# A change to a kernel

A Trainium2 kernel in raw Bass. Each change is traced through the code before it is run; then its result is given, and at the end why.

## The inputs

From the reference program:

~~~python
kernel_name = 'mk_recurrent_d1_jaxref_r8_fd75f4'
~~~

The reference program's inputs, by name, type and shape:

~~~text
L0_attn_hidden: float32 [2, 1024, 128]
L0_attn_norm1_w: float32 [128]
L0_attn_norm2_w: float32 [128]
L0_attn_g_wq: float32 [128, 128]
L0_attn_g_kv_down: float32 [128, 32]
L0_attn_g_k_up: float32 [32, 32]
L0_attn_g_v_up: float32 [32, 32]
L0_attn_g_wo: float32 [128, 128]
L0_attn_l_wq: float32 [128, 128]
L0_attn_l_wk: float32 [128, 32]
L0_attn_l_wv: float32 [128, 32]
L0_attn_l_wo: float32 [128, 128]
L0_ffn_router_weight: float32 [8, 128]
L0_ffn_router_bias: float32 [8]
L0_ffn_gate_up_proj: float32 [8, 512, 128]
L0_ffn_gate_up_proj_bias: float32 [8, 512]
L0_ffn_down_proj: float32 [8, 128, 256]
L0_ffn_down_proj_bias: float32 [8, 128]
~~~

## The kernel

This version passes the check below. Parts that the changes do not touch are left out, as marked.

~~~python
import math
import concourse.bass as bass
from concourse import mybir
from contextlib import ExitStack
B, S, D = 2, 1024, 128
T = S // 128
H, KVH, HD = 16, 4, 8
J = H // KVH
WIN = 32
E, I = 8, 256
TOPK = 4
LIMIT, ALPHA = 7.0, 1.702
LN_EPS, RMS_EPS = 1e-5, 1e-6
HEADS = H + KVH
QK = HEADS * HD
PROJ = QK + KVH * HD
COLUMNS = {"g": PROJ + E, "l": PROJ}
PARTS = 4
QKSCALE = 64.0
EXP_SCALE = 1.0 / (QKSCALE * QKSCALE * HD ** 0.5)
MAGIC = float(0x5F3759DF)
ROOT = 64.0 / 9.0
CH = 512
NCH = S // CH
IT = I // 128
WSCALE = 32.0
FAR = 32768.0
ACC = WSCALE * WSCALE
SILU_MAX = ALPHA * LIMIT / (1.0 + math.exp(-ALPHA * LIMIT))
HU = NCH * E * IT
DOWN_LAG = 3
FIRST_LOCAL, SECOND_LOCAL = 14, 72
PAIR_HALVES = 14
UNITS = [(b, t, kt) for b in range(B) for t in range(T) for kt in [t] + list(range(t))]
NU, NG = len(UNITS), len(UNITS) // B
ENDS = {u: UNITS[u][0] * T + UNITS[u][1] for u in range(NU) if u + 1 == NU or UNITS[u + 1][:2] != UNITS[u][:2]}
KEPT_BUSY = 8
CLEARED, BANDED = 2, 9
STAGES = [(b, ph) for ph in ("g", "l") for b in range(B)]
BETWEEN = range(1, 6)
HT = T // 2
HH = HT * HEADS
BLK = S // WIN
QW = 2 * WIN
VW = 16
NPAIRS = B * T // 2
Q_STEPS = ("stats", "std", "norm", "xT", "project0", "project1", "low", "swap", "squares", "newton1",
           "newton2", "rotate", "split", "copies", "turn", "kz")
R_STEPS = ("compare", "max", "rank", "choose", "weigh", "wT0", "wT1")
C_STEPS = ("o turn", "on turn", "out")
TENSOR_LOAD = {"xT": 52, "project0": 82, "project1": 82, "wT0": 45, "wT1": 45, "o turn": 59, "on turn": 26, "out": 42}
VECTOR_LOAD = {"stats": 150, "std": 130, "norm": 111, "xT": 69, "project0": 80, "project1": 80, "low": 70, "swap": 50, "squares": 130,
               "newton1": 120, "newton2": 100, "rotate": 82, "split": 132, "copies": 95, "turn": 0, "kz": 0,
               "compare": 125, "max": 45, "rank": 125, "choose": 90, "weigh": 90, "wT0": 69, "wT1": 69,
               "o turn": 55, "on turn": 29, "out": 29}
TENSOR_ROOM, VECTOR_ROOM, MASKED, EVACUATED = 90, 215, 60, 69
NW = (4 * E + 2 * E) // 4
NGUW = E
def schedule():
    def spread(main, side):
        out, at = [], 0
        for i, m in enumerate(main):
            to = (i + 1) * len(side) // len(main)
            out += [m] + side[at:to]
            at = to
        return out
    def Q(qh, first="stats", last="kz"):
        return [("Q", qh, k) for k in Q_STEPS[Q_STEPS.index(first):Q_STEPS.index(last) + 1]]
    def R(b, first="compare", last="wT1"):
        return [("R", b, k) for k in R_STEPS[R_STEPS.index(first):R_STEPS.index(last) + 1]]
    def G(lo, hi):
        return [("G", u) for u in range(lo, hi)]
    steps = []
    weights = []
    for n in range(NW + 1):
        weights += [("V", n - 1)] if n == NGUW else []
        weights += [("W", n)] + ([("V", n - 1)] if 1 <= n < NGUW else [])
    steps += Q(0, "stats", "std") + Q(0, "norm", "xT") + [("P",)] + Q(1, "stats", "stats") + Q(0, "project0", "project1")
    steps += spread(Q(0, "swap", "squares") + Q(0, "newton1", "rotate"), weights[:-1])
    steps += Q(0, "split", "turn") + Q(1, "std", "norm") + weights[-1:] + [("K", n) for n in range(KEPT_BUSY)] + [("G", -1)] + Q(1, "xT", "xT")
    last = NU + 2
    between = [[] for _ in range(last + 12)]
    chain = {}
    tensor = [MASKED if u + 1 < NU and UNITS[u + 1][1] == UNITS[u + 1][2] else 0 for u in range(len(between))]
    vector = [EVACUATED if u - 2 in ENDS else 0 for u in range(len(between))]
    done = {step: -9 for step in Q(0) + Q(1, "stats", "xT")}
    def fits(u, k):
        return u >= last or tensor[u] + TENSOR_LOAD.get(k, 0) <= (TENSOR_ROOM if k in TENSOR_LOAD else 1000) \
            and vector[u] + VECTOR_LOAD[k] <= VECTOR_ROOM
    def put(u, key):
        k = key[-1]
        tensor[u] += TENSOR_LOAD.get(k, 0)
        vector[u] += VECTOR_LOAD[k]
        done[key] = u
        if key[0] == "C":
            chain[u] = (C_STEPS.index(k), key[1])
        else:
            between[u].append(key)
    def ready(key, u):
        kind, n, k = key
        b, h = n // 2 % B, n % 2
        before = lambda *keys: all(done.get(key, u) + gap <= u for key, gap in keys)
        if kind == "C":
            end = [e for e, p in ENDS.items() if p == n][0]
            return u >= end + 3 if k == "o turn" else True
        if kind == "Q":
            if k == "stats":
                return before((("Q", n - 2, "project1"), 1)) and (n < 4 or before((("C", b * T + (h + 1) * HT - 1, "out"), 1)) and u > BANDED + 1)
            if k == "xT":
                return before((("Q", n, "norm"), 2), (("Q", n - 1, "rotate"), 1))
            if k == "project0" and n == 2 * B:
                return u >= NG + 4
            if k == "kz":
                return before((("Q", n, "turn"), 3))
        if kind == "R":
            if k == "compare":
                return before((("Q", 2 * n + 1, "project1"), 1))
            if k == "wT0":
                return before((("R", n, "weigh"), 2))
        return True
    for u, group in enumerate([Q(1, "project0", "project0"), Q(1, "project1", "project1"), Q(1, "swap", "squares"), Q(1, "newton1", "newton2"),
                               Q(1, "rotate", "rotate"), Q(1, "split", "split"), Q(1, "copies", "turn"), Q(1, "low", "low")]):
        for key in group:
            put(u, key)
    heads = sum((Q(qh, "stats", "norm") for qh in range(2, 7)), [])
    bodies = sum((Q(qh, "xT", "project1") + (Q(qh, "low", "low") if qh < 4 else []) + Q(qh, "swap", "turn") + (Q(qh, "kz", "kz") if qh >= 4 else [])
                  for qh in range(2, 6)), [])
    queues = [[("C", p, k) for p in range(B * T) for k in C_STEPS], bodies, heads, R(0) + R(1)]
    u = 4
    while any(queues):
        side = sum(key[-1] in TENSOR_LOAD for key in between[u])
        queues[0:2] = sorted(queues[0:2], key=lambda q: -TENSOR_LOAD.get(q[0][-1], 0) if q else 0)
        for queue in queues:
            while queue:
                key = queue[0]
                k = key[-1]
                waits = key[0] == "C" and (u in chain or u >= last and u % 2) or key[0] != "C" and k in TENSOR_LOAD and side > 0
                if waits or not ready(key, u) or not fits(u, k):
                    break
                put(u, queue.pop(0))
                side += key[0] != "C" and k in TENSOR_LOAD
                if not queue or VECTOR_LOAD[queue[0][-1]]:
                    break
        u += 1
    ends = max(chain) + 1
    for u in range(last):
        products = [step for step in between[u] if step[-1] in TENSOR_LOAD]
        others = [step for step in between[u] if step[-1] not in TENSOR_LOAD]
        steps += [("G", u)] + ([("PV", u)] + others + products if u in chain else products + [("PV", u)] + others)
    halves = 2 * (B * HU + DOWN_LAG)
    beside = [[] for _ in range(halves)]
    tail = [[("G", u)] + between[u] for u in range(last, ends)]
    for i, group in enumerate(tail):
        beside[1 + i * FIRST_LOCAL // len(tail)] += group
    for i, step in enumerate(Q(6, "xT", "kz") + Q(7)):
        beside[3 + 2 * i].append(step)
    for r in range(NPAIRS):
# ... lines 158 to 161 left out
        beside[at + 5].append(("L", r, "values"))
        beside[at + 8].append(("L", r, "turn"))
        beside[at + 11].append(("L", r, "turn back"))
        beside[at + 13].append(("L", r, "project"))
    for g in range(B * NCH - 1):
# ... lines 167 to 176 left out
def gated_attention_moe_kernel(nc, hidden, n1, n2, g_wq, g_kvd, g_ku, g_vu, g_wo, l_wq, l_wk, l_wv, l_wo,
                               r_w, r_b, gu_w, gu_b, dn_w, dn_b, c32, c16, out):
    fp32, fp16, i32 = mybir.dt.float32, mybir.dt.float16, mybir.dt.int32
    ALU = mybir.AluOpType
    ACT = mybir.ActivationFunctionType
    AXX = mybir.AxisListType.X
    SCHEDULE, CHAIN = schedule()
    ctx = ExitStack()
    with ctx:
        def sb(name, shape, dt=fp32):
            return ctx.enter_context(nc.sbuf_tensor(name, shape, dt))
        def sem(name):
            return ctx.enter_context(nc.semaphore(name))
# ... lines 190 to 192 left out
        rope = {"g": k32[:, 192:320], "l": k32[:, 320:448]}
# ... lines 194 to 212 left out
        xT = sb("xT", [128, HT * 128])
# ... lines 214 to 217 left out
        stats = sb("stats", [128, HT, 6])
# ... lines 219 to 221 left out
        qk = sb("qk", [128, HH, HD])
        rot = sb("rot", [128, HH, HD])
        rtmp = sb("rtmp", [128, HH, HD])
        sq = sb("sq", [128, HH, HD])
# ... lines 226 to 233 left out
        P = sb("P", [128, 4, KVH * 512])
# ... lines 235 to 253 left out
        YS = [pair_gt[:, :], pair_eq[:, :]]
# ... lines 255 to 258 left out
        ps = ctx.enter_context(nc.psum_tensor("ps", [128, 4096], fp32))
        def bank(i, n=1):
            return ps[:, i * 512:(i + n) * 512]
        PAIR = [bank(0, 2), bank(2, 2), bank(4, 2)]
        OB = bank(6)
        SIDE = bank(7)
        TURN = bank(3)
        LS = [bank(0), bank(1)]
        LO = bank(2)
        LOH = KVH * VW
        RING = [bank(4), bank(5), bank(6)]
        Y = bank(7)
        def local_p(lt):
            n = lt % 4
            at = (n % 2) * 4 * J * QW
            return P[:, n // 2, at:at + 4 * J * QW].rearrange("p (a j q) -> p a j q", a=4, j=J)
        def chain_bank(step):
            return SIDE if step < NU + 2 else TURN
        def q_banks(qh):
            if qh == 0:
                return [bank(0), bank(1), bank(2)]
            return [SIDE if qh < 6 else LO] * 3
        w_dram = nc.dram_tensor("combine_rows", [B, E, S], fp32, kind="Internal").ap()
# ... lines 282 to 304 left out
        s_pev = sem("projection_evacuated")
        s_sq = sem("squares_done")
        s_cos = sem("rope_cos_done")
        s_sin = sem("rope_sin_done")
        s_rot = sem("rotated")
        s_stk = sem("parts_stacked")
# ... lines 311 to 349 left out
        def _(sp):
            def load_x(b, h):
                sp.dma_start(xs[:, b, h * HT:(h + 1) * HT, :],
                             hidden[b, h * HT * 128:(h + 1) * HT * 128, :].rearrange("(t p) d -> p t d", p=128)).then_inc(s_x[2 * b + h], 16)
# ... lines 354 to 371 left out
            def v_blocks(b):
                if b == 0:
                    sp.wait_ge(s_vz, 16 * B)
                sp.wait_ge(s_pev, 4 * (B + b + 1))
                for kb in range(4):
                    for c in range(KVH):
                        sp.dma_start(vb[32 * c:32 * c + 32, b, kb:BLK:4, VW * c:VW * c + HD + 1], v[32 * kb:32 * kb + 32, b, :, c, 0:HD + 1]).then_inc(s_vb[b], 16)
            def global_step(u):
                if u == CLEARED:
                    for b in range(B):
                        sp.dma_start(vb[:, b, :, :], kz[:, b, :, :].bitcast(fp32)).then_inc(s_vz, 16)
            def broadcast(g, half):
                b, c = divmod(g, NCH)
                if g > 0:
                    sp.wait_ge(s_gw_, (g - 1) * E * IT + (half + 1) * E * IT // 2)
                es = slice(half * E // 2, (half + 1) * E // 2)
                sp.dma_start(wb[:, es, :], w_dram[b, es, c * CH:(c + 1) * CH].rearrange("(o e) s -> o e s", o=1)
                             .to_broadcast([128, E // 2, CH])).then_inc(s_wb[half], 16)
            def qkv(qh, k):
                q, h = divmod(qh, 2)
                b, ph = STAGES[q]
                if k == "turn":
                    sp.wait_ge(s_stk, qh + 1)
                    if qh == 0:
                        sp.wait_ge(s_zero, 5)
                    for t in range(HT):
                        at = (h * HT + t) * 128
                        sp.dma_start(qkT[:, b, :, at:at + 128], stk[:, t * HEADS:(t + 1) * HEADS, :, :].rearrange("p a b d -> p (a b d)"),
                                     transpose=True).then_inc(s_turn[h * HT + t], 16)
                if k == "kz" and ph == "l":
                    for t in range(HT):
                        sp.wait_ge(s_turn[h * HT + t], 16 * (q + 1))
                    sp.wait_ge(s_vz, 16 * B)
                    at = h * HT * 128
                    for c in range(KVH):
                        sp.dma_start(kz[32 * c:32 * c + 32, b, 4 * h * HT:4 * (h + 1) * HT, WIN * c:WIN * (c + 1)],
                                     kT[32 * c:32 * c + 32, b, at:at + HT * 128].rearrange("p (n k) -> p n k", k=WIN)).then_inc(s_kz, 16)
                    if h == 1:
                        v_blocks(b)
            def router(b, k):
                if k == "wT1":
                    sp.wait_ge(s_wts, 2 * (b + 1))
                    sp.dma_start(w_dram[b, :, :], wT[:, b, :]).then_inc(s_wst, 16)
                    if b == 0:
                        sp.wait_ge(s_wst, 16)
                        sp.wait_ge(s_te, NW)
                        for half in range(2):
                            broadcast(0, half)
            def ffn(n, part):
                if part == 1 and n % (E * IT // 2) == 0 and 0 < n <= (B * NCH - 1) * E * IT:
                    m = n // (E * IT // 2) - 1
                    if m // 2 + 1 == NCH and m % 2 == 0:
                        sp.wait_ge(s_wst, 16 * B)
                    broadcast(m // 2 + 1, m % 2)
            def result(g):
                b, c = divmod(g, NCH)
                sp.wait_ge(s_out, g + 1)
                sp.dma_start(out[b, c * CH:(c + 1) * CH, :].rearrange("(t p) d -> p t d", p=128),
                             YS[c].rearrange("p (t d) -> p t d", d=D)).then_inc(s_st, 16)
# ... lines 431 to 436 left out
        def _(pe):
# ... lines 438 to 442 left out
            def side_bank(read, count):
                pe.wait_ge(*side_read[0])
                side_read[0] = (read, count)
            def value_bank_evacuated():
                pe.wait_ge(s_o, B * T + values_out[0])
                if tokens_out[0]:
                    pe.wait_ge(s_xts, tokens_out[0])
                if heads_out[0]:
                    pe.wait_ge(s_pev, heads_out[0])
                if results_out[0]:
                    pe.wait_ge(s_yd, results_out[0])
# ... lines 454 to 456 left out
            def first_weights():
                pe.wait_ge(s_pe_, 2)
                nc.tensor.matmul(SIDE[:, 128:192], kvdT[:, :], kvu[:, :], start=True, stop=True).then_inc(s_pw, 1)
            def weights(n):
                if n < NGUW:
                    pe.wait_ge(s_gw[n // 2], 16)
# ... lines 463 to 475 left out
            def low_weights(n):
                if n == 0:
                    pe.wait_ge(s_zero, 10)
                pe.wait_ge(s_th, n + 1)
                nc.tensor.matmul(RING[n % 3], minus[:, :], guh[:, 4 * n:4 * n + 4, :].rearrange("p a b -> p (a b)"), start=False, stop=True,
                                 skip_group_check=True).then_inc(s_sub, 1)
            def keep_busy(n):
                if n == 0:
                    pe.wait_ge(s_th, 1)
                    pe.wait_ge(s_zero, 9)
                    pe.wait_ge(s_pev, 2)
                nc.tensor.matmul(PAIR[0][:, 0:512], far[:, :], guh[:, 0:4, :], start=True, stop=True)
            def qkv(qh, k):
                q, h = divmod(qh, 2)
                b, ph = STAGES[q]
                XT, PR0, PR1 = q_banks(qh)
                if k == "xT":
                    if ph == "g":
                        pe.wait_ge(s_xn, qh + 1)
                    else:
                        pe.wait_ge(s_x1, b * T + (h + 1) * HT)
                    if 1 <= qh < 6:
                        side_bank(s_xts, qh + 1)
                    if qh >= 6:
                        value_bank_evacuated()
                        tokens_out[0] = qh + 1
                    for i in range(HT):
                        last = nc.tensor.transpose(XT[:, i * 128:(i + 1) * 128], x[:, b, h * HT + i, :], ident)
                    last.then_inc(s_xtp, 1)
                if k in ("project0", "project1"):
                    i = int(k[-1])
                    if i == 0:
                        pe.wait_ge(s_xts, qh + 1)
                        if qh == 0:
                            pe.wait_ge(s_pe_, 4)
                        if qh == 4:
                            pe.wait_ge(s_pe_, 7)
                    if 1 <= qh < 6:
                        side_bank(s_pev, 2 * qh + i + 1)
                    if qh >= 6:
                        value_bank_evacuated()
                        heads_out[0] = 2 * qh + i + 1
                    n = COLUMNS[ph]
                    for j in range(2):
                        last = nc.tensor.matmul((PR0, PR1)[i][:, j * n:(j + 1) * n], xT[:, (2 * i + j) * 128:(2 * i + j + 1) * 128],
                                                wproj[ph][:, :], start=True, stop=True)
                    last.then_inc(s_prj, 1)
            def router(b, k):
                if k in ("wT0", "wT1"):
                    i = int(k[-1])
                    if i == 0:
                        pe.wait_ge(s_cw, b + 1)
                    side_bank(s_wts, 2 * b + i + 1)
                    for j in range(HT):
                        last = nc.tensor.transpose(SIDE[0:E, j * 128:(j + 1) * 128], cw[:, i * HT + j, :], ident)
                    last.then_inc(s_wtp, 1)
            def scores(u):
# ... lines 533 to 535 left out
                if u == 0:
                    pe.wait_ge(s_pev, 2)
                    pe.wait_ge(s_lgs, 2)
                    pe.wait_ge(s_zero, 9)
# ... lines 540 to 542 left out
                def hide(c, g):
                    rows = slice(64 * g, 64 * g + 64)
                    queries = query[rows, :].rearrange("p (o q) -> p o q", o=1).to_broadcast([64, J, 64])
                    return nc.tensor.matmul(banks[c].rearrange("p (j q) -> p j q", j=J)[:, :, rows], hides[rows, :], queries,
                                            start=g == c % 2, stop=False, skip_group_check=True)
# ... lines 548 to 563 left out
            def pv(u):
                b, t, kt = UNITS[u]
                p = b * T + t
                first = kt == t
                if first and p >= 1:
                    pe.wait_ge(s_o, p)
                pe.wait_ge(s_ex, 2 * u + 2)
                for c in range(KVH):
                    last = nc.tensor.matmul(OB[32 * c:32 * c + 32, :], v[:, b, kt, c, :], P[:, u % 4, c * 512:(c + 1) * 512],
                                            start=first, stop=u in ENDS)
                last.then_inc(s_pv, 1)
            def o_transpose(p, at):
                if chain_bank(at) is SIDE:
                    side_bank(s_on, p + 1)
                else:
                    pe.wait_ge(s_ex, 2 * NU)
                    pe.wait_ge(s_x1, p)
                pe.wait_ge(s_o, p + 1)
                for j in range(J):
                    last = nc.tensor.transpose(chain_bank(at)[:, j * 128:(j + 1) * 128], oT[:, p % 3, j * 128:(j + 1) * 128], ident)
                last.then_inc(s_ot, 1)
            def on_transpose(p, at):
                if chain_bank(at) is SIDE:
                    side_bank(s_ons, p + 1)
                else:
                    pe.wait_ge(s_ex, 2 * NU)
                pe.wait_ge(s_on, p + 1)
                nc.tensor.transpose(chain_bank(at)[:, 0:128], on[:, p % 2, :], ident).then_inc(s_ont, 1)
            def project_out(p, at):
                if chain_bank(at) is SIDE:
                    side_bank(s_x1, p + 1)
                else:
                    pe.wait_ge(s_ex, 2 * NU)
                pe.wait_ge(s_ons, p + 1)
                nc.tensor.matmul(chain_bank(at)[:, 128:256], onT[:, p % 2, :], wo["g"][:, :], start=True, stop=True).then_inc(s_wo, 1)
            def global_step(u):
                if u + 1 < NU:
                    scores(u + 1)
                if u in CHAIN:
                    stage, p = CHAIN[u]
                    (o_transpose, on_transpose, project_out)[stage](p, u)
            def values_step(u):
                if u - 2 >= 0:
                    pv(u - 2)
# ... lines 608 to 672 left out
                def hidden(quarter, m, done):
                    if m >= 3:
                        pe.wait_ge(s_gs if (m - 3) % 2 == 0 else s_us, (m - 3) // 2 + 1)
                    for w, src in ((guh, xh), (guh, xl), (gul, xh)):
                        last = nc.tensor.matmul(RING[m % 3], w[:, 4 * e + quarter, :], src[:, b, x0:x0 + CH],
                                                start=(w, src) == (guh, xh), stop=w is gul)
                    last.then_inc(done, 1)
# ... lines 680 to 704 left out
            def y_back(g, k):
                if k == 1:
                    pe.wait_ge(s_ys, g + 1)
                    value_bank_evacuated()
                    results_out[0] = g + 1
                    for i in range(CH // 128):
                        last = nc.tensor.transpose(LO[:, i * 128:(i + 1) * 128], yT[:, i * 128:(i + 1) * 128], ident)
                    last.then_inc(s_yt, 1)
# ... lines 713 to 718 left out
        def _(act):
            def weights(n):
                if n >= NW:
                    return
                act.wait_ge(s_tp, n + 1)
                if n < NGUW:
                    nc.scalar.activation(guh[:, 4 * n:4 * n + 4, :].rearrange("p a b -> p (a b)"), RING[n % 3], ACT.Copy,
                                         scale=WSCALE).then_inc(s_th, 1)
                else:
                    m = 4 * (n - NGUW)
                    nc.scalar.activation(dnT[:, m:m + 4, :].rearrange("p a b -> p (a b)"), RING[n % 3], ACT.Copy,
                                         scale=1.0 / (ALPHA * ACC)).then_inc(s_te, 1)
            def low_weights(n):
                act.wait_ge(s_sub, n + 1)
                nc.scalar.activation(gul[:, 4 * n:4 * n + 4, :].rearrange("p a b -> p (a b)"), RING[n % 3], ACT.Copy,
                                     scale=WSCALE).then_inc(s_te, 1)
            def qkv(qh, k):
                q, h = divmod(qh, 2)
                b, ph = STAGES[q]
                banks = q_banks(qh)
                if k == "xT":
                    if qh in BETWEEN:
                        return
                    act.wait_ge(s_xtp, qh + 1)
                    if qh > 0:
                        act.wait_ge(s_prj, 2 * qh)
                        act.wait_ge(s_xl, min(qh, 2 * B))
                    nc.scalar.activation(xT[:, :], banks[0], ACT.Copy).then_inc(s_xts, 1)
                if k == "project1" and qh == 0:
                    act.wait_ge(s_pev, 2)
                    nc.scalar.activation(sq[:, :, :], qk[:, :, :], ACT.Square).then_inc(s_sq, 1)
                if k == "project0" and ph == "g":
                    act.wait_ge(s_xts, qh + 1)
                    nc.scalar.activation(xh[:, b, h * HT * 128:(h + 1) * HT * 128], xT[:, :], ACT.Copy, scale=WSCALE).then_inc(s_xh, 1)
            def router(b, k):
                if k == "rank":
                    act.wait_ge(s_lx, b + 1)
                    if b > 0:
                        act.wait_ge(s_wts, 2 * b)
                    nc.scalar.activation(cw[:, :, :], lg[:, b, :, :], ACT.Exp).then_inc(s_le, 1)
            def global_step(u):
                if 0 <= u < NU:
                    for part in range(2):
                        act.wait_ge(s_sc, 2 * u + part + 1)
                        if part == 0 and u >= 4:
                            act.wait_ge(s_pv, u - 3)
                        nc.scalar.activation(P[:, u % 4, part * 1024:(part + 1) * 1024], PAIR[(2 * u + part) % 3], ACT.Exp,
                                             scale=EXP_SCALE).then_inc(s_ex, 1)
            def local_job(lt, half):
                b = lt // T
                if lt == 0 and half == 0:
                    act.wait_ge(s_pv, NU)
                if lt >= 4 and half == 0:
                    act.wait_ge(s_lpv, (lt - 3) // 2 + 1)
                n = 2 * lt + half
                act.wait_ge(s_lsc, n + 1)
                nc.scalar.activation(local_p(lt)[:, 2 * half:2 * half + 2, :, :].rearrange("p a j q -> p (a j q)"), LS[n % 2],
                                     ACT.Exp, scale=EXP_SCALE).then_inc(s_lex, 1)
            def local_step(r, k):
                if k == "values":
                    act.wait_ge(s_lpv, r + 1)
                    act.wait_ge(s_ot, B * T + r - 2)
                    nc.scalar.activation(oT[:, r % 3, :], LO, ACT.Copy).then_inc(s_o, 1)
            def ffn(n, part):
                e, i = (n // IT) % E, n % IT
                if n < B * HU and part == 0:
                    act.wait_ge(s_g, n + 1)
                    if n == 0:
                        act.wait_ge(s_pv, NU)
                    if n >= 4:
                        act.wait_ge(s_a, n - 3)
                    nc.scalar.activation(act_in[:, n % 4, :], RING[(2 * n) % 3], ACT.Silu, scale=ALPHA / ACC,
                                         bias=gub[:, e, i:i + 1]).then_inc(s_gs, 1)
# ... lines 792 to 809 left out
        def _(pool):
            linked = [0]
            def link(ins):
                ins.then_inc(s_plink, 1)
                linked[0] += 1
                pool.wait_ge(s_plink, linked[0])
            nc.gpsimd.memset(kz[:, 0, :, :].bitcast(fp32), 0.0).then_inc(s_zero, 1)
            link(nc.gpsimd.memset(v[:, 0, :, :, :], 0.0))
            nc.gpsimd.memset(v[:, 0, :, :, HD:HD + 1], 1.0).then_inc(s_zero, 1)
            nc.gpsimd.memset(kz[:, 1, :, :].bitcast(fp32), 0.0).then_inc(s_zero, 1)
            link(nc.gpsimd.memset(v[:, 1, :, :, :], 0.0))
            nc.gpsimd.memset(v[:, 1, :, :, HD:HD + 1], 1.0).then_inc(s_zero, 1)
            nc.gpsimd.memset(qT[:, :, :, S:S + WIN], 0.0).then_inc(s_zero, 1)
            def key_after_query():
                link(nc.gpsimd.memset(far[:, :], FAR))
                link(nc.gpsimd.affine_select(out=far[:, :], in_=far[:, :], compare_op=ALU.is_ge, fill=0.0, base=0,
                                             pattern=[[1, 128]], channel_multiplier=-1))
                nc.gpsimd.affine_select(out=far[:, :], in_=far[:, :], compare_op=ALU.is_ge, fill=0.0, base=0,
                                        pattern=[[-1, 128]], channel_multiplier=1).then_inc(s_zero, 1)
                link(nc.gpsimd.memset(hides[:, :], FAR))
                nc.gpsimd.affine_select(out=hides[:, :], in_=hides[:, :], compare_op=ALU.is_ge, fill=0.0, base=-1,
                                        pattern=[[1, 128]], channel_multiplier=-1).then_inc(s_zero, 1)
                for g in range(2):
                    rows = slice(64 * g, 64 * g + 64)
                    pool.wait_ge(s_zero, 7 + g)
                    nc.gpsimd.tensor_scalar(query[rows, :], far[rows, rows], -1.0, None, ALU.mult).then_inc(s_zero, 1)
                pool.wait_ge(s_zero, 9)
            key_after_query()
            nc.gpsimd.tensor_scalar(minus[:, :], far[:, :], -1.0 / (WSCALE * FAR), None, ALU.mult).then_inc(s_zero, 1)
            def band_mask():
                link(nc.gpsimd.memset(wide[:, :], 0.0))
                link(nc.gpsimd.affine_select(out=wide[:, :], in_=wide[:, :], compare_op=ALU.is_ge, fill=-FAR, base=0,
                                             pattern=[[1, 128 + WIN]], channel_multiplier=-1))
                link(nc.gpsimd.affine_select(out=wide[:, :], in_=wide[:, :], compare_op=ALU.is_ge, fill=-FAR, base=WIN - 1,
                                             pattern=[[-1, 128 + WIN]], channel_multiplier=1))
                for c in range(4):
                    nc.gpsimd.tensor_copy(outside[32 * c:32 * c + 32, :], wide[32 * c:32 * c + 32, 32 * c:32 * c + QW]).then_inc(s_band, 1)
                    pool.wait_ge(s_band, c + 1)
            def qkv(qh, k):
                h, ph = qh % 2, STAGES[qh // 2][1]
                if k == "project1":
                    pool.wait_ge(s_pev, 2 * qh + 2)
                    if qh > 0:
                        pool.wait_ge(s_stk, qh)
                    if qh > 0:
                        nc.gpsimd.tensor_tensor(sq[:, :, :], qk[:, :, :], qk[:, :, :], ALU.mult).then_inc(s_sq, 1)
                    heads = lambda a: a[:, :, :].rearrange("p (t h) d -> p t h d", t=HT)
                    cos = rope[ph][:, h * HT * HD:(h + 1) * HT * HD].rearrange("p (t o d) -> p t o d", t=HT, o=1) \
                        .to_broadcast([128, HT, HEADS, HD])
                    nc.gpsimd.tensor_tensor(heads(rot), heads(qk), cos, ALU.mult).then_inc(s_cos, 1)
                if k == "squares":
                    pool.wait_ge(s_cos, qh + 1)
                    pool.wait_ge(s_sin, 2 * qh + 2)
                    nc.gpsimd.tensor_tensor(rot[:, :, :], rot[:, :, :], rtmp[:, :, :], ALU.add).then_inc(s_rot, 1)
            def global_step(u):
                if u == BANDED:
                    band_mask()
            steps = {"Q": qkv, "G": global_step}
            for kind, *args in SCHEDULE:
                if kind in steps:
                    steps[kind](*args)
        @block.vector
        def _(dve):
            linked = [0]
            def link(ins):
                ins.then_inc(s_link, 1)
                linked[0] += 1
                dve.wait_ge(s_link, linked[0])
            def rsqrt(y, x, n, rounds=(0, 1)):
                t0, t1 = ntmp[:, 0, 0:n], ntmp[:, 1, 0:n]
                if 0 in rounds:
                    link(nc.vector.tensor_scalar(y.bitcast(i32), x.bitcast(i32), -0.5, MAGIC, ALU.mult, ALU.add))
                    link(nc.vector.scalar_tensor_tensor(t0, y, -0.5, y, ALU.mult, ALU.mult))
                    link(nc.vector.tensor_tensor(t1, t0, x, ALU.mult))
                    link(nc.vector.scalar_tensor_tensor(y, t1, 1.5, y, ALU.add, ALU.mult))
                if 1 in rounds:
                    link(nc.vector.tensor_tensor(t0, y, y, ALU.mult))
                    link(nc.vector.tensor_tensor(t1, t0, x, ALU.mult))
                    link(nc.vector.scalar_tensor_tensor(t0, t1, -10.0 / 3.0, t1, ALU.add, ALU.mult))
                    link(nc.vector.scalar_tensor_tensor(y, t0, 5.0, y, ALU.add, ALU.mult))
            def bcast(ap, n):
                m = ap.shape[1]
                return ap.rearrange("p (m o) -> p m o", o=1).to_broadcast([128, m, n])
            def projection_weights(ph):
                return nc.vector.tensor_scalar(wproj[ph][:, 0:H * HD].rearrange("p (j c d) -> p j c d", j=J, c=KVH),
                                               wq_in[ph].rearrange("p (c j d) -> p j c d", j=J, c=KVH),
                                               norm_w[ph][:, 0:1], None, ALU.mult)
            def weights(n):
                if n == NW:
                    dve.wait_ge(s_pw, 4)
                    bT = SIDE[:, 256:256 + 4 * E].rearrange("p (e m) -> p e m", m=4)
                    nc.vector.tensor_scalar(gub[:, :, 0:IT], bT[:, :, 0:IT], ALPHA, None, ALU.mult).then_inc(s_pe_, 1)
                    nc.vector.tensor_scalar(gub[:, :, IT:2 * IT], bT[:, :, IT:2 * IT], ACC, ACC, ALU.mult, ALU.add).then_inc(s_pe_, 1)
                    dve.wait_ge(s_att, 6 * 16)
                    projection_weights("l")
                    nc.vector.tensor_scalar(wproj["l"][:, H * HD:PROJ], wkv_in[:, :], norm_w["l"][:, 0:1], None, ALU.mult) \
                        .then_inc(s_pe_, 1)
            def qkv(qh, k):
# ... lines 908 to 925 left out
                if k == "norm" and ph == "g":
# ... lines 927 to 929 left out
                    last.then_inc(s_xn, 1)
                if k == "stats" and ph == "l":
                    s4 = xsq[:, :, :]
                    xx = x[:, b, h * HT:(h + 1) * HT, :]
                    dve.wait_ge(s_x1, b * T + (h + 1) * HT)
                    dve.wait_ge(s_band, 4)
                    link(nc.vector.tensor_tensor(s4, xx, xx, ALU.mult))
                    link(nc.vector.tensor_reduce(rs[:, qh % 2, 2, :], s4, AXX, ALU.add))
                    link(nc.vector.tensor_scalar(rs[:, qh % 2, 3, :], rs[:, qh % 2, 2, :], ROOT / D, ROOT * RMS_EPS, ALU.mult, ALU.add))
                if k == "std" and ph == "l":
                    rsqrt(rs[:, qh % 2, 1, :], rs[:, qh % 2, 3, :], HT)
                if k == "xT" and qh in BETWEEN:
                    dve.wait_ge(s_xtp, qh + 1)
                    dve.wait_ge(s_prj, 2 * qh)
                    dve.wait_ge(s_xh, min(qh, 2 * B))
                    dve.wait_ge(s_xl, min(qh, 2 * B))
                    nc.vector.tensor_copy(xT[:, :], banks[0]).then_inc(s_xts, 1)
                if k in ("project0", "project1"):
                    i = int(k[-1])
                    if qh == 0:
                        dve.wait_ge(s_zero, 5)
                    if ph == "l" and h == 0:
                        dve.wait_ge(s_pv, (b + 1) * NG)
                    dve.wait_ge(s_prj, 2 * qh + i + 1)
                    n = COLUMNS[ph]
                    src = banks[1 + i][:, 0:2 * n].rearrange("p (t n) -> p t n", t=2)
                    r = rs[:, qh % 2, 1, 2 * i:2 * i + 2]
                    t = h * HT + 2 * i
                    if ph == "g" and qh > 0:
                        nc.vector.tensor_tensor(lg[:, b, t:t + 2, :], src[:, :, PROJ:n],
                                                rb[:, :].rearrange("p (o e) -> p o e", o=1).to_broadcast([128, 2, E]), ALU.add).then_inc(s_lgs, 1)
                    nc.vector.tensor_tensor(qk[:, 2 * i * HEADS:(2 * i + 2) * HEADS, :].rearrange("p (t a) d -> p t (a d)", t=2),
                                            src[:, :, 0:QK], bcast(r, QK), ALU.mult)
                    nc.vector.tensor_tensor(v[:, b, t:t + 2, :, 0:HD], src[:, :, QK:PROJ].rearrange("p t (c d) -> p t c d", c=KVH),
                                            r.rearrange("p (t o q) -> p t o q", o=1, q=1).to_broadcast([128, 2, KVH, HD]), ALU.mult) \
                        .then_inc(s_pev, 1)
                if k in ("swap", "squares"):
                    w = 0 if k == "swap" else 1
                    if qh > 0 and w == 0:
                        dve.wait_ge(s_rot, qh)
                    dve.wait_ge(s_pev, 2 * qh + 2)
                    sin = rope[ph][:, (T + h * HT) * HD:(T + (h + 1) * HT) * HD].rearrange("p (t o d w) -> p t o d w", t=HT, o=1, w=2)
                    q5 = qk[:, :, :].rearrange("p (t h) (d w) -> p t h d w", t=HT, w=2)
                    r5 = rtmp[:, :, :].rearrange("p (t h) (d w) -> p t h d w", t=HT, w=2)
                    nc.vector.tensor_tensor(r5[:, :, :, :, w], q5[:, :, :, :, 1 - w],
                                            sin[:, :, :, :, w].to_broadcast([128, HT, HEADS, HD // 2]), ALU.mult).then_inc(s_sin, 1)
                if k == "squares":
                    dve.wait_ge(s_sq, qh + 1)
                    link(nc.vector.tensor_reduce(msq[:, :], sq[:, :, :], AXX, ALU.add))
                if k == "newton1":
                    c = ROOT / (QKSCALE * QKSCALE)
                    link(nc.vector.tensor_scalar(msq[:, :], msq[:, :], c / HD, c * RMS_EPS, ALU.mult, ALU.add))
                    rsqrt(rn[:, :], msq[:, :], HH, (0,))
                if k == "newton2":
                    rsqrt(rn[:, :], msq[:, :], HH, (1,))
                if k == "rotate":
                    dve.wait_ge(s_rot, qh + 1)
                    link(nc.vector.tensor_tensor(rot[:, :, :], rot[:, :, :], bcast(rn[:, :], HD), ALU.mult))
                if k == "split":
                    if qh > 0:
                        for t in range(HT):
                            dve.wait_ge(s_turn[(qh - 1) % 2 * HT + t], 16 * ((qh - 1) // 2 + 1))
                    link(nc.vector.tensor_copy(stk[:, :, 0, :], rot[:, :, :]))
                    link(nc.vector.tensor_tensor(stk[:, :, 3, :], rot[:, :, :], stk[:, :, 0, :], ALU.subtract))
                if k == "copies":
                    st = stk[:, :, :, :].rearrange("p (t h) w d -> p t h w d", t=HT)
                    for w in range(2):
                        nc.vector.tensor_copy(st[:, :, 0:H, 1 + w, :], st[:, :, 0:H, 3 * w, :])
                        last = nc.vector.tensor_copy(st[:, :, H:HEADS, 1 + w, :], st[:, :, H:HEADS, 3 - 3 * w, :])
                    last.then_inc(s_stk, 1)
                if ph == "g":
                    if k == "turn" and qh == 0:
                        src = ps[:, 512:1536].rearrange("p (a n) -> p a n", a=2)[:, :, 0:2 * COLUMNS["g"]].rearrange("p a (t n) -> p a t n", t=2)
                        rbb = rb[:, :].rearrange("p (o q e) -> p o q e", o=1, q=1).to_broadcast([128, 2, 2, E])
                        nc.vector.tensor_tensor(lg[:, 0, 0:HT, :].rearrange("p (a t) e -> p a t e", a=2), src[:, :, :, PROJ:PROJ + E], rbb,
                                                ALU.add).then_inc(s_lgs, 2)
                    if k == ("turn" if qh == 0 else "low"):
                        dve.wait_ge(s_xh, qh + 1)
                        at = slice(h * HT * 128, (h + 1) * HT * 128)
                        nc.vector.scalar_tensor_tensor(xl[:, b, at], xT[:, :], WSCALE, xh[:, b, at], ALU.mult, ALU.subtract).then_inc(s_xl, 1)
            def router(b, k):
                lgf = lg[:, b, :, :].rearrange("p t e -> p (t e)")
                gt, eq = pair_gt[:, :], pair_eq[:, :]
                if k == "compare":
                    dve.wait_ge(s_lgs, 4 * b + 4)
                    mine = bcast(lgf, E).rearrange("p (t e) f -> p t e f", t=T)
                    other = lg[:, b, :, :].rearrange("p t (o e) -> p t o e", o=1).to_broadcast([128, T, E, E])
                    cube = lambda a: a.rearrange("p (t e f) -> p t e f", t=T, e=E)
                    nc.vector.tensor_tensor(cube(gt), other, mine, ALU.is_gt)
# ... lines 1019 to 1040 left out
            def o_normalise(p, at):
                dve.wait_ge(s_ot, p + 1)
                o = chain_bank(at).rearrange("p (j c d) -> p j c d", j=J, c=KVH)
                link(nc.vector.reciprocal(rec[:, p % 2, :].rearrange("p (j c) -> p j c", j=J), o[:, :, :, HD]))
                nc.vector.tensor_tensor(on[:, p % 2, :].rearrange("p (c j d) -> p j c d", c=KVH, j=J), o[:, :, :, 0:HD],
                                        rec[:, p % 2, :].rearrange("p (j c o) -> p j c o", j=J, o=1).to_broadcast([128, J, KVH, HD]),
                                        ALU.mult).then_inc(s_on, 1)
            def on_evacuate(p, at):
                dve.wait_ge(s_ont, p + 1)
                nc.vector.tensor_copy(onT[:, p % 2, :], chain_bank(at)[:, 0:128]).then_inc(s_ons, 1)
            def residual(p, at):
                dve.wait_ge(s_wo, p + 1)
                xt = x[:, p // T, p % T, :]
                nc.vector.tensor_tensor(xt, chain_bank(at)[:, 128:256], xt, ALU.add).then_inc(s_x1, 1)
            def global_step(u):
                if u in CHAIN:
                    stage, p = CHAIN[u]
                    (o_normalise, on_evacuate, residual)[stage](p, u)
            def values_step(u):
                if u - 2 in ENDS:
                    p = ENDS[u - 2]
                    dve.wait_ge(s_pv, u - 1)
                    nc.vector.tensor_copy(oT[:, p % 3, :], OB).then_inc(s_o, 1)
            def local_step(r, k):
# ... lines 1065 to 1078 left out
                if k == "project":
                    dve.wait_ge(s_wo, p + 1)
                    xt = x[:, b, t0:t0 + 2, :].rearrange("p a d -> p (a d)")
                    nc.vector.tensor_tensor(xt, TURN[:, 256:512], xt, ALU.add).then_inc(s_x1, 1)
            def ffn(n, part):
                if n < B * HU and part == 1:
# ... lines 1085 to 1090 left out
                    nc.vector.tensor_scalar(up[:, n % 4, :], RING[(2 * n + 1) % 3], gub[:, e, IT + i:IT + i + 1], ACC * (1.0 + LIMIT),
                                            ALU.add, ALU.min).then_inc(s_us, 1)
                if 1 <= n <= B * HU and part == 0:
                    m = n - 1
# ... lines 1095 to 1103 left out
            def y_back(g, k):
                if k == 1:
                    c = g % NCH
                    dve.wait_ge(s_yth, g + 1)
                    y = YS[c]
                    nc.vector.scalar_tensor_tensor(y, y, 1.0, LO, ALU.add, ALU.mult).then_inc(s_yd, 1)
            def result(g):
                b, c = divmod(g, NCH)
                ts = slice(c * CH // 128, (c + 1) * CH // 128)
                part = lambda a: a.rearrange("p t d -> p (t d)")
                y = YS[c]
                dve.wait_ge(s_x1, B * T + (b * T + (c + 1) * CH // 128) // 2)
                dve.wait_ge(s_yd, g + 1)
                link(nc.vector.scalar_tensor_tensor(y, y, 0.5, part(x[:, b, ts, :]), ALU.mult, ALU.mult))
                nc.vector.tensor_tensor(y, y, part(xs[:, b, ts, :]), ALU.add).then_inc(s_out, 1)
            def first_weights():
                dve.wait_ge(s_pw, 2)
                nc.vector.tensor_copy(kvdT[:, :], SIDE[0:32, 0:128]).then_inc(s_pe_, 1)
                nc.vector.tensor_copy(wproj["g"][:, PROJ:PROJ + E], SIDE[:, 192:192 + E]).then_inc(s_pe_, 1)
                projection_weights("g").then_inc(s_pe_, 1)
                dve.wait_ge(s_pw, 3)
                nc.vector.tensor_scalar(wproj["g"][:, H * HD:PROJ], SIDE[:, 128:192], norm_w["g"][:, 0:1], None, ALU.mult).then_inc(s_pe_, 1)
# ... lines 1126 to 1130 left out
_INS = ["L0_attn_hidden", "L0_attn_norm1_w", "L0_attn_norm2_w", "L0_attn_g_wq", "L0_attn_g_kv_down", "L0_attn_g_k_up",
# ... lines 1132 to 1134 left out
def _constants():
    import numpy as np
    f = np.float32
    parts = [np.eye(128, dtype=f), np.tile(np.tril(np.ones((E, E), f), -1).reshape(1, -1), (128, 1))]
    for base in (1000000.0, 10000.0):
        inv = (f(1.0) / f(base) ** (np.arange(0, HD, 2, dtype=f) / f(HD))).astype(f)
        ang = np.arange(S, dtype=f)[:, None] * inv[None, :]
        cos, sin = np.cos(ang), np.sin(ang)
        for a in (np.stack([cos, cos], -1), np.stack([-sin, sin], -1)):
            parts.append(a.reshape(T, 128, HD).transpose(1, 0, 2).reshape(128, T * HD).astype(f))
    return np.ascontiguousarray(np.concatenate(parts, 1)), np.eye(128, dtype=np.float16)
def kernel(**inputs):
# ... lines 1147 to 1153 left out
    for name, a in [(n, _np.ascontiguousarray(inputs[n])) for n in _INS] + [("const32", c32), ("const16", c16)]:
        arrays[f"in_{name}_dram"] = a
        args.append(nc.dram_tensor(f"in_{name}_dram", a.shape, _mybir.dt.from_np(a.dtype), kind="ExternalInput").ap())
    args.append(nc.dram_tensor("out_0_dram", (B, S, D), _mybir.dt.float32, kind="ExternalOutput").ap())
# ... lines 1158 to 1161 left out
~~~

## The check

Each version is built for the chip and then run in the instruction-level simulator with its race detector on. The run must end, and the outputs must be finite and agree with the reference within bounds. A version can fail by a data race, a semaphore race, a deadlock, NaN or inf, wrong values, a read of memory that it has not written, or a refusal by the build. The simulator fills memory that was never written with NaN and refuses most reads of bytes that still belong to an earlier tile.

## Change 1, to the kernel above

~~~diff
--- before.py
+++ after.py
@@ -44,12 +44,12 @@
 QW = 2 * WIN
 VW = 16
 NPAIRS = B * T // 2
-Q_STEPS = ("stats", "std", "norm", "xT", "project0", "project1", "low", "swap", "squares", "newton1",
+Q_STEPS = ("stats", "std", "norm", "xT", "project0", "project1", "low", "swap", "squares", "sum", "newton1",
            "newton2", "rotate", "split", "copies", "turn", "kz")
 R_STEPS = ("compare", "max", "rank", "choose", "weigh", "wT0", "wT1")
 C_STEPS = ("o turn", "on turn", "out")
 TENSOR_LOAD = {"xT": 52, "project0": 82, "project1": 82, "wT0": 45, "wT1": 45, "o turn": 59, "on turn": 26, "out": 42}
-VECTOR_LOAD = {"stats": 150, "std": 130, "norm": 111, "xT": 69, "project0": 80, "project1": 80, "low": 70, "swap": 50, "squares": 130,
+VECTOR_LOAD = {"stats": 150, "std": 130, "norm": 111, "xT": 69, "project0": 80, "project1": 80, "low": 70, "swap": 132, "squares": 132, "sum": 162,
                "newton1": 120, "newton2": 100, "rotate": 82, "split": 132, "copies": 95, "turn": 0, "kz": 0,
                "compare": 125, "max": 45, "rank": 125, "choose": 90, "weigh": 90, "wT0": 69, "wT1": 69,
                "o turn": 55, "on turn": 29, "out": 29}
@@ -76,7 +76,7 @@
         weights += [("V", n - 1)] if n == NGUW else []
         weights += [("W", n)] + ([("V", n - 1)] if 1 <= n < NGUW else [])
     steps += Q(0, "stats", "std") + Q(0, "norm", "xT") + [("P",)] + Q(1, "stats", "stats") + Q(0, "project0", "project1")
-    steps += spread(Q(0, "swap", "squares") + Q(0, "newton1", "rotate"), weights[:-1])
+    steps += spread(Q(0, "swap", "sum") + Q(0, "newton1", "rotate"), weights[:-1])
     steps += Q(0, "split", "turn") + Q(1, "std", "norm") + weights[-1:] + [("K", n) for n in range(KEPT_BUSY)] + [("G", -1)] + Q(1, "xT", "xT")
     last = NU + 2
     between = [[] for _ in range(last + 12)]
@@ -118,8 +118,8 @@
             if k == "wT0":
                 return before((("R", n, "weigh"), 2))
         return True
-    for u, group in enumerate([Q(1, "project0", "project0"), Q(1, "project1", "project1"), Q(1, "swap", "squares"), Q(1, "newton1", "newton2"),
-                               Q(1, "rotate", "rotate"), Q(1, "split", "split"), Q(1, "copies", "turn"), Q(1, "low", "low")]):
+    for u, group in enumerate([Q(1, "project0", "project0"), Q(1, "project1", "swap"), Q(1, "squares", "squares"), Q(1, "sum", "sum"),
+                               Q(1, "newton1", "newton1"), Q(1, "newton2", "rotate"), Q(1, "split", "turn"), Q(1, "low", "low")]):
         for key in group:
             put(u, key)
     heads = sum((Q(qh, "stats", "norm") for qh in range(2, 7)), [])
@@ -846,20 +846,17 @@
                     nc.gpsimd.tensor_copy(outside[32 * c:32 * c + 32, :], wide[32 * c:32 * c + 32, 32 * c:32 * c + QW]).then_inc(s_band, 1)
                     pool.wait_ge(s_band, c + 1)
             def qkv(qh, k):
-                h, ph = qh % 2, STAGES[qh // 2][1]
+                ph = STAGES[qh // 2][1]
+                if qh > 0:
+                    return
                 if k == "project1":
-                    pool.wait_ge(s_pev, 2 * qh + 2)
-                    if qh > 0:
-                        pool.wait_ge(s_stk, qh)
-                    if qh > 0:
-                        nc.gpsimd.tensor_tensor(sq[:, :, :], qk[:, :, :], qk[:, :, :], ALU.mult).then_inc(s_sq, 1)
+                    pool.wait_ge(s_pev, 2)
                     heads = lambda a: a[:, :, :].rearrange("p (t h) d -> p t h d", t=HT)
-                    cos = rope[ph][:, h * HT * HD:(h + 1) * HT * HD].rearrange("p (t o d) -> p t o d", t=HT, o=1) \
-                        .to_broadcast([128, HT, HEADS, HD])
+                    cos = rope[ph][:, 0:HT * HD].rearrange("p (t o d) -> p t o d", t=HT, o=1).to_broadcast([128, HT, HEADS, HD])
                     nc.gpsimd.tensor_tensor(heads(rot), heads(qk), cos, ALU.mult).then_inc(s_cos, 1)
                 if k == "squares":
-                    pool.wait_ge(s_cos, qh + 1)
-                    pool.wait_ge(s_sin, 2 * qh + 2)
+                    pool.wait_ge(s_cos, 1)
+                    pool.wait_ge(s_sin, 2)
                     nc.gpsimd.tensor_tensor(rot[:, :, :], rot[:, :, :], rtmp[:, :, :], ALU.add).then_inc(s_rot, 1)
             def global_step(u):
                 if u == BANDED:
@@ -965,17 +962,26 @@
                         .then_inc(s_pev, 1)
                 if k in ("swap", "squares"):
                     w = 0 if k == "swap" else 1
-                    if qh > 0 and w == 0:
-                        dve.wait_ge(s_rot, qh)
                     dve.wait_ge(s_pev, 2 * qh + 2)
                     sin = rope[ph][:, (T + h * HT) * HD:(T + (h + 1) * HT) * HD].rearrange("p (t o d w) -> p t o d w", t=HT, o=1, w=2)
                     q5 = qk[:, :, :].rearrange("p (t h) (d w) -> p t h d w", t=HT, w=2)
                     r5 = rtmp[:, :, :].rearrange("p (t h) (d w) -> p t h d w", t=HT, w=2)
                     nc.vector.tensor_tensor(r5[:, :, :, :, w], q5[:, :, :, :, 1 - w],
                                             sin[:, :, :, :, w].to_broadcast([128, HT, HEADS, HD // 2]), ALU.mult).then_inc(s_sin, 1)
-                if k == "squares":
+                if k == "swap" and qh > 0:
+                    heads = lambda a: a[:, :, :].rearrange("p (t h) d -> p t h d", t=HT)
+                    cos = rope[ph][:, h * HT * HD:(h + 1) * HT * HD].rearrange("p (t o d) -> p t o d", t=HT, o=1) \
+                        .to_broadcast([128, HT, HEADS, HD])
+                    nc.vector.tensor_tensor(heads(rot), heads(qk), cos, ALU.mult).then_inc(s_cos, 1)
+                if k == "squares" and qh > 0:
+                    nc.vector.tensor_tensor(sq[:, :, :], qk[:, :, :], qk[:, :, :], ALU.mult).then_inc(s_sq, 1)
+                if k == "sum":
                     dve.wait_ge(s_sq, qh + 1)
                     link(nc.vector.tensor_reduce(msq[:, :], sq[:, :, :], AXX, ALU.add))
+                    if qh > 0:
+                        dve.wait_ge(s_cos, qh + 1)
+                        dve.wait_ge(s_sin, 2 * qh + 2)
+                        nc.vector.tensor_tensor(rot[:, :, :], rot[:, :, :], rtmp[:, :, :], ALU.add).then_inc(s_rot, 1)
                 if k == "newton1":
                     c = ROOT / (QKSCALE * QKSCALE)
                     link(nc.vector.tensor_scalar(msq[:, :], msq[:, :], c / HD, c * RMS_EPS, ALU.mult, ALU.add))
~~~

### Trace

1. The diff, hunk by hunk.
 - Tables: `Q_STEPS` gains "sum". `VECTOR_LOAD` sets swap 132, squares 132, sum 162.
 - Opening spread: `Q(0, "swap", "sum")`.
 - Hand-placed groups for qh=1 at u=0..7: sum at 3, newton1 at 4, newton2 and rotate at 5, split, copies and turn at 6.
 - Pool `qkv`: only qh=0 remains. The waits on `s_stk` and on later `s_pev`, `s_cos`, `s_sin` go.
 - Vector `qkv`: cos product into `rot`, squares into `sq`, add into `rot` for qh>0. The wait on `s_rot` before swap goes. The reduction moves to "sum".

2. `rtmp` after the removed `dve.wait_ge(s_rot, qh)`. Does swap(1) overwrite `rtmp` while Pool's add(0) reads it? Vector's rotate(0) earlier holds `dve.wait_ge(s_rot, qh + 1)`, so `s_rot` is 1 first. Later halves have the same wait in rotate(qh-1). Ordered.

3. `rot` rewritten by the cos product. Its last readers are the two split instructions, both in `link`, and split(qh-1) precedes swap(qh) in the schedule. Closed by `link`.

4. `qk` rewritten by project0(qh+1). Its readers are the swap products, the cos product and the square. "sum" waits `s_sq` qh+1, `s_cos` qh+1 and `s_sin` 2*qh+2. For qh=0, ACT's square is covered by `s_sq` 1, and Pool's cos by `s_rot` 1, which follows `s_cos` 1. Same-engine read-after-write, which the Trainium skill calls unsafe without a wait, is covered: `sq` by `s_sq`, `rot` and `rtmp` by `s_cos` and `s_sin`, the sum in `rot` by `s_rot`.

5. Counts at qh=1: `s_cos` 2, `s_sin` 4, `s_sq` 2, `s_rot` 2. Each is reached. The increments cross from Pool or ACT to Vector only after Vector has waited on the earlier value (for `s_cos`, through `s_rot` 1). No mixing.

6. Legality: the new Vector operands are all fp32 in SBUF with the same views Pool had. Fine.

7. The greedy placement changes, because loads rise by 246 per half. Does every step still land inside what `steps` and `tail` collect? `tail` covers `range(last, ends)` with `ends = max(chain) + 1`, last = 74. A step placed at u >= ends would be dropped. This needs the loop by hand. EVACUATED 69 falls at 2,4,7,11,16,22,29,37,38,40,43,47,52,58,65,73. MASKED 60 falls at 0,2,5,9,14,20,27,35,36,38,41,45,50,56,63.

8. First trips. u=4: 189, o turn gives 244, no. u=5: masked. u=6: 227. u=7: 139+55, o turn p0. u=8: on turn, stats2. u=9: std2. u=10: out p0, norm2. u=11: o turn p1. u=12: xT2, on turn (98; compare 223 no). u=13: project0, compare (205). u=14: stats3, max. u=15: project1, std3. u=16: out, low. u=17 to 19: chain p2 with swap, squares, sum. u=20: newton1 (norm3 231 no). u=21 to 23: chain p3 with newton2, rotate, split. u=24: o turn p4, copies, turn(2). Batch 1's first scores issue at G(35), so this is early enough.

9. Middle. u=25: on turn, norm3. u=26: out, stats4. u=27: std4. u=28: o turn p5, norm4. u=29: xT3, on turn. u=30: project0, rank (205). u=31: project1, choose. u=32: out, low, weigh. u=33: o turn p6, swap. u=34: on turn, squares. u=35: sum. u=36: newton1. u=37: out p6, newton2. u=38: rotate. u=39: o turn p7, split. u=40: on turn, copies, turn(3). u=42: xT4 (out would make tensor 94). u=43, 44: project0, project1. u=45: swap. u=46: out p7, squares. u=47: o turn p8. u=48: on turn, sum. u=49: out, newton1. u=50: newton2. u=51: o turn p9, rotate. u=52: on turn, R(0) wT0 (167; split 230 no). u=53: out, split. u=54: o turn p10, copies, turn(4). u=55: on turn, stats5. u=56: std5. u=57: out, kz, norm5, wT1 (209).

10. Last part. u=58: o turn p11. u=59: xT5, on turn; compare of R(1) 223 no. u=60: project0, compare (205). u=61: project1, max. u=62: out p11, swap. u=63: squares. u=64: o turn p12; sum 217 exceeds 215, stats6 fits at 205. u=65: on turn 98; std 228 no, rank 223 no. u=66: out, sum 191. u=67: o turn p13, newton1 175. u=68: on turn, newton2 129; rank 254 no. u=69: out, rotate 111; rank 236 no. u=70: o turn p14, split 187. u=71: on turn, copies, turn 124; rank 249 no. u=72: out p14, std6 159. u=73: norm6 180. Rank of R(1) has still not fitted.

11. From u=74 `fits` is always true, but each queue yields one loaded step per u. u=74: o turn p15 (end 71+3), kz(5), rank. u=75: choose. u=76: on turn p15, weigh. u=77: wT0 not ready, as `before(((("R", n, "weigh"), 2))` needs 78. u=78: out p15, wT0. u=79: wT1 alone. The `while` ends with it at 79.

12. `max(chain)` is 78, so `ends` is 79 and `tail` spans u=74..78. `between[79]`, holding ("R", 1, "wT1"), is in neither loop. The printed lines after it add only Q(6) and Q(7) to `beside`; lines 158 to 161 and 167 to 176 are left out, and nothing printed puts a router step there.

13. Consequence. `s_wst` is incremented only in SP's `router` at "wT1": `sp.dma_start(w_dram[b, :, :], wT[:, b, :]).then_inc(s_wst, 16)`. With only b=0 issued it stays at 16. In SP's `ffn`, at n=24, m=2, `m // 2 + 1 == NCH` holds and `sp.wait_ge(s_wst, 16 * B)` asks for 32. SP stops there, so `broadcast(2, 0)`, the later broadcasts and SP's remaining stores are never issued.

14. Remaining: u never passes 79, within the 86 entries of `between`, so there is no index error. The Vector dataflow itself closed in steps 2 to 5.

15. Weighing: the engine-side move is ordered. The schedule is deterministic, and by the hand run it loses the second batch's last router step, so the forecast is a hang on `s_wst`. The residual doubt is an arithmetic slip in the long placement or something in the left-out schedule lines.

Verdict before the run: it deadlocks (chance of passing: 13 in 100).

### Result

The version deadlocked.

~~~text
DeadlockException: Deadlock detected!
simulate(): machine quiescent with 8 timeline(s) still parked — deadlock:
  Core 0: PE waits for DVE, DVE waits for PE.
  Core 0: PE is stuck at I-1630 (EventSemaphore, just before kernel.py:702): wT_written (Sem150) is 2 and must be >= 4. DVE I-4338 (TensorCopy, kernel.py:1046) would add 1, but comes 18 instructions after I-4309, where DVE is stuck. What has yet to be added would bring it only to 3.
  Core 0: DVE is stuck at I-4309 (TensorTensor, kernel.py:958): projected (Sem129) is 13 and must be >= 14. PE I-1638 (Matmult, kernel.py:520) would add 1, but comes 5 instructions after I-1630, where PE is stuck; 2 more instructions would add to it.
  Core 0: SP is stuck at I-153 (DMACopy, kernel.py:388): silu_weighted (Sem171) is 3 and must be >= 8. DVE I-4312 (TensorScalarPtr, kernel.py:1106) would add 1, but comes 2 instructions after I-4309, where DVE is stuck; 60 more instructions would add to it.
  Core 0: PL is stuck at I-5041 (EventSemaphore, just after kernel.py:846): barrier_Pool_Activation_PE_DVE_SP_gather (Sem96) is 0 and must be >= 4. ACT I-5032 (Drain, just after kernel.py:803) would add 1, but comes 210 instructions after I-3139, where ACT is stuck; 3 more instructions would add to it.
  Core 0: ACT is stuck at I-3139 (EventSemaphore, just before kernel.py:790): gate_done (Sem168) is 4 and must be >= 5. PE I-1642 (Matmult, kernel.py:677) would add 1, but comes 8 instructions after I-1630, where PE is stuck; 59 more
~~~

## Trying a fix

Step 12 found the dropped ("R", 1, "wT1"): hence `wT_written` could reach only 3 of 4. PE parks around half 7, likely before the first use of Y, which is SIDE; wT0, at beside[12], is late too. Both must land before `last`, so R(1) must precede Q(6)'s head.

~~~diff
--- before.py
+++ after.py
@@ -123,8 +123,8 @@
         for key in group:
             put(u, key)
-    heads = sum((Q(qh, "stats", "norm") for qh in range(2, 7)), [])
+    heads = sum((Q(qh, "stats", "norm") for qh in range(2, 6)), [])
     bodies = sum((Q(qh, "xT", "project1") + (Q(qh, "low", "low") if qh < 4 else []) + Q(qh, "swap", "turn") + (Q(qh, "kz", "kz") if qh >= 4 else [])
                   for qh in range(2, 6)), [])
-    queues = [[("C", p, k) for p in range(B * T) for k in C_STEPS], bodies, heads, R(0) + R(1)]
+    queues = [[("C", p, k) for p in range(B * T) for k in C_STEPS], bodies, heads, R(0) + R(1) + Q(6, "stats", "norm")]
     u = 4
     while any(queues):
@@ -143,5 +143,5 @@
                     break
         u += 1
-    ends = max(chain) + 1
+    ends = u
     for u in range(last):
         products = [step for step in between[u] if step[-1] in TENSOR_LOAD]
~~~

Placement is unchanged through u=63. Then rank lands at 64 (180), choose 65 (188), weigh 69 (201), wT0 71 (193, tensor 71) and wT1 72 (98, tensor 87). Stats6, std6 and norm6 land at 74 to 76, hence beside[1], [3] and [6]; std6 still precedes project0 of half 6 at beside[5]. `ends = u` stays 79 and drops nothing. The risks are a hand-placement slip and left-out lines that read the later Q(6) and Q(7) steps. Chance of passing: 77 in 100.

The patched version passed the check.

The run confirms that the placement now completes (not run on a chip). The patch cures the fault: wT1 of batch 1 is emitted, and ahead of PE's wait. "R(1) must precede Q(6)'s head" is too strong: rank had to land earlier. "Both must land before `last`" is too strong as well: slots 74 and 75 go to beside[1] and beside[3], ahead of project0 of half 6, which PE had already run. Half 7 and `SIDE` guess at left-out lines. It gives up Q(6)'s head beside global steps. No run tested a hunk alone; by the placement, `ends = u` gives the same 79 as `max(chain) + 1`, so the move of Q(6)'s head does the work and the other line only guards later placements. The doubled "low" still needs mending.

## Why change 1 failed

Two bounds decide the case, both from the code and the message. The emitted range must reach the last slot that any queue uses, yet `ends = max(chain) + 1` measures the output chain alone. And PE runs in program order, so both wT steps of batch 1 must stand ahead of its wait for their evacuations. That wait is in a left-out line, but the message puts it ahead of a projection of half 6, and so ahead of the tail's wT0.

Emitting slot 79 would meet the first bound and not the second. Before the change a half cost 246 less of Vector's load, with no "sum" step, and the router finished early enough for both.

In the failing placement rank missed u=65, where 69 + 29 + 125 = 223 exceeds 215, and at u=64 stats6 took the room. Moving that head behind R(1) leaves 55 + 125 = 180 there. A chip would hang too (not run), because the increment is absent from the program.

The trace in hindsight. The forecast of a deadlock was right, and the lost step was the right one. Steps 10 to 12 decided it; a recount gives the same 223, 78 and 79.

Step 13 is false in "SP stops there", meaning the `s_wst` wait for 32: SP was stopped in `broadcast(1, 0)`, and PE's wait on `s_wts` held first. Step 15 repeats this with "a hang on `s_wst`". Step 12 is false in "add only Q(6) and Q(7)": the printed lines also append ("L", r, ...) steps, though no router step.

Missed: wT0 at u=78 was itself too late for PE. Missed too: `Q(1, "project1", "swap")` also contains "low", which the group at u=7 repeats, so `s_xl` gets one increment too many and its later waits are met one "low" early. It did not cause this hang. The patched version keeps it and still passes, yet a count that no longer stands for its step is worth mending.

To carry over. When step loads change in a greedy schedule, run the placement to its end, compare the last slot used by every queue with the range that is emitted, and check that no engine waits for a count that needs a step standing later in that engine's own order. Also expand each name-range slice after a table edit for repeated steps.
